# A change to a kernel

A Trainium2 kernel in Tile for eight cores. Each change is traced through the code before it is run; then its result is given, and at the end why.

## The inputs

From the reference program:

~~~python
kernel_name = 'mk_flamingo_gated_d1_seqx_r8_66e871'
~~~

The reference program's inputs, by name, type and shape, before any split over the cores:

~~~text
x: bfloat16 [8, 256, 128]
ctx_1024: bfloat16 [8, 64, 128]
g_xattn: bfloat16 [1]
g_ffn: bfloat16 [1]
L0_xattn_Wq: bfloat16 [128, 128]
L0_xattn_bq: bfloat16 [128]
L0_xattn_Wk: bfloat16 [128, 128]
L0_xattn_bk: bfloat16 [128]
L0_xattn_Wv: bfloat16 [128, 128]
L0_xattn_bv: bfloat16 [128]
L0_xattn_Wo: bfloat16 [128, 128]
L0_xattn_bo: bfloat16 [128]
L0_ffn_w_router: bfloat16 [128, 8]
L0_ffn_w1: bfloat16 [8, 128, 512]
L0_ffn_b1: bfloat16 [8, 512]
L0_ffn_w2: bfloat16 [8, 512, 128]
L0_ffn_b2: bfloat16 [8, 128]
~~~

## The kernel

This version passes the check below.

~~~python
import concourse.bass as bass
import concourse.tile as tile
from concourse import mybir
F32, BF, FH, I32 = mybir.dt.float32, mybir.dt.bfloat16, mybir.dt.float16, mybir.dt.int32
A = mybir.AluOpType
AF = mybir.ActivationFunctionType
AX = mybir.AxisListType
D, H, HD, N, NT, E, F = 128, 16, 8, 64, 2, 8, 512
TOPK = 32
EPS = 1e-5
CORES = ("core_a", "core_b", "hbm")
def input_shard_spec():
    return {"x": (CORES, None, None), "ctx_1024": (CORES, None, None)}
def sort_layers():
    out = []
    n = 1
    while n < 32:
        d = n
        while d >= 1:
            out.append((n, d))
            d //= 2
        n *= 2
    return out
class Plan:
    LAG = {"V": 127, "S": 150, "P": 195, "G": 130, "D": 0}
    def __init__(self):
        self.ops, self.writer, self.readers, self.bank, self.users = [], {}, {}, {}, {}
    def psum(self, name, tag):
        self.bank[name] = tag
        self.users[name] = []
    def __call__(self, eng, ns, w, r, fn, bias=0):
        k = len(self.ops)
        deps = set()
        w, r = w.split(), r.split()
        for n in r:
            if n in self.writer:
                deps.add(self.writer[n])
            else:
                raise ValueError(n)
        for n in w:
            if n in self.writer:
                deps.add(self.writer[n])
            deps.update(self.readers.get(n, ()))
        deps.discard(k)
        for n in r:
            self.readers.setdefault(n, set()).add(k)
        for n in w:
            self.writer[n] = k
            self.readers[n] = set()
        bases = {n.split(".")[0] for n in w + r}
        for b in bases:
            if b in self.users:
                self.users[b].append(k)
        self.ops.append(
            dict(eng=eng if isinstance(eng, dict) else {eng: ns}, deps=deps, fn=fn, bias=bias,
                 banks=[b for b in bases if b in self.bank])
        )
        return k
    def lag(self, a, b):
        return 0 if a == b == "P" else self.LAG[a[0]]
    def run(self, bufs, tol):
        ops = self.ops
        rank = [0.0] * len(ops)
        for k in reversed(range(len(ops))):
            o = ops[k]
            rank[k] += min(o["eng"].values()) + o["bias"]
            e = min(o["eng"], key=o["eng"].get)
            for d in o["deps"]:
                ed = min(ops[d]["eng"], key=ops[d]["eng"].get)
                rank[d] = max(rank[d], rank[k] + self.lag(ed, e))
        prio = rank
        free = {}
        end, on, order = {}, {}, []
        slots = {t: [None] * n for t, n in bufs.items()}
        turn = {t: 0 for t in bufs}
        placed = set()
        todo = set(range(len(ops)))
        while todo:
            cands = {}
            for k in todo:
                o = ops[k]
                if any(d not in end for d in o["deps"]):
                    continue
                t0 = 0.0
                ok = True
                for b in o["banks"]:
                    if b not in placed:
                        tag = self.bank[b]
                        prev = slots[tag][turn[tag] % bufs[tag]]
                        if prev is not None:
                            if any(u not in end for u in self.users[prev]):
                                ok = False
                                break
                            t0 = max([t0] + [end[u] + self.LAG[on[u][0]] for u in self.users[prev]])
                if not ok:
                    continue
                best = None
                for e, ns in o["eng"].items():
                    s = max([t0, free.get(e, 0.0)] + [end[d] + self.lag(on[d], e) for d in o["deps"]])
                    if best is None or s + ns < best[0] + best[2]:
                        best = (s, e, ns)
                cands.setdefault(best[1], []).append((k,) + best)
            pick = None
            for e, lst in cands.items():
                lst.sort(key=lambda c: -prio[c[0]])
                chosen = lst[0]
                for c in lst[1:]:
                    if c[1] + c[3] <= chosen[1] + tol.get(e, 0) and c[1] < chosen[1]:
                        chosen = c
                        break
                if pick is None or chosen[1] < pick[1]:
                    pick = chosen
            k, s, e, ns = pick
            for b in ops[k]["banks"]:
                if b not in placed:
                    placed.add(b)
                    tag = self.bank[b]
                    slots[tag][turn[tag] % bufs[tag]] = b
                    turn[tag] += 1
            end[k], on[k] = s + ns, e
            free[e] = s + ns
            order.append((k, e))
            todo.discard(k)
        for k, e in order:
            ops[k]["fn"](e)
        self.trace = [(ops[k], e, end[k]) for k, e in order]
def kernel(tc, ins, outs):
    nc = tc.nc
    out = outs[0]
    V, S, G, PE = nc.vector, nc.scalar, nc.gpsimd, nc.tensor
    ENG = {"V": V, "S": S, "G": G, "P": PE}
    x_d, ctx_d = ins["x"], ins["ctx_1024"]
    BIG = 1e30
    RS8 = float(HD) ** -0.5
    BANKS = {"sc": 1, "h": 2, "m": 1, "y": 1}
    order = {mybir.EngineType.PE, mybir.EngineType.Activation, mybir.EngineType.DVE, mybir.EngineType.Pool}
    with tc.sbuf_pool(name="const", bufs=1) as cp, tc.psum_pool(name="psc", bufs=1) as psc, tc.psum_pool(
        name="psm", bufs=1
    ) as psm:
        def sb(shape, dtype, name):
            return cp.tile(shape, dtype, name=name)
        plan = Plan()
        shapes, tiles = {}, {}
        def psum(name, shape, dtype, tag):
            shapes[name] = (shape, dtype, tag)
            plan.psum(name, tag)
        def P(name):
            if name not in tiles:
                shape, dtype, tag = shapes[name]
                pool = psc if tag == "sc" else psm
                tiles[name] = pool.tile(shape, dtype, name=name, tag=tag, bufs=BANKS[tag])
            return tiles[name]
        def evac(e, out, in_):
            (S.copy if e == "S" else ENG[e].tensor_copy)(out, in_)
        every = [sb([128, 8, D], BF, f"every{t}") for t in range(NT)]
        mine = [sb([128, D], BF, f"mine{t}") for t in range(NT)]
        with tc.collective(
            replica_groups=[list(range(8))], shared_outs=[every[0][:], every[1][:]], sems=2
        ) as cc, tc.manual_schedule(engines=order):
            x_s = sb([128, NT, D], BF, "x_s")
            wk_s = sb([D, D], BF, "wk_s")
            ctx_s = sb([N, D], BF, "ctx_s")
            wq_s = sb([D, D], BF, "wq_s")
            bq_s = sb([1, D], BF, "bq_s")
            wv_s = sb([D, D], BF, "wv_s")
            wo_s = sb([D, D], BF, "wo_s")
            bv_s = sb([D, 1], BF, "bv_s")
            bo_s = sb([1, D], BF, "bo_s")
            g_s = sb([128, 2], BF, "g_s")
            wr_s = sb([D, E], BF, "wr_s")
            b1_s = sb([1, E, F], BF, "b1_s")
            b2_s = sb([E, D], BF, "b2_s")
            w1_s = sb([D, E, F], BF, "w1_s")
            w2_s = sb([128, E, 4, D], BF, "w2_s")
            S.preload_act_table_set("natural_log_exp_and_others")
            nc.sync.dma_start(out=x_s[:], in_=x_d[0, :, :].rearrange("(p t) d -> p t d", t=NT))
            nc.sync.dma_start(out=wk_s[:], in_=ins["L0_xattn_Wk"][:, :])
            nc.sync.dma_start(out=ctx_s[:], in_=ctx_d[0, :, :])
            nc.sync.dma_start(out=wq_s[:], in_=ins["L0_xattn_Wq"][:, :])
            nc.sync.dma_start(out=bq_s[:], in_=ins["L0_xattn_bq"][:].rearrange("(o d) -> o d", o=1))
            nc.sync.dma_start(out=wv_s[:], in_=ins["L0_xattn_Wv"][:, :])
            nc.sync.dma_start(out=w1_s[:, 0:4, :], in_=ins["L0_ffn_w1"][0:4, :, :].rearrange("e h f -> h e f"))
            nc.sync.dma_start(
                out=b1_s[:], in_=ins["L0_ffn_b1"][:, :].unsqueeze(0)
            )
            nc.sync.dma_start(out=w1_s[:, 4:8, :], in_=ins["L0_ffn_w1"][4:8, :, :].rearrange("e h f -> h e f"))
            nc.sync.dma_start(out=wo_s[:], in_=ins["L0_xattn_Wo"][:, :])
            nc.sync.dma_start(out=bv_s[:], in_=ins["L0_xattn_bv"][:].rearrange("(p o) -> p o", o=1))
            nc.sync.dma_start(out=bo_s[:], in_=ins["L0_xattn_bo"][:].rearrange("(o d) -> o d", o=1))
            nc.sync.dma_start(out=g_s[:, 0:1], in_=ins["g_xattn"][:].partition_broadcast(128))
            nc.sync.dma_start(out=g_s[:, 1:2], in_=ins["g_ffn"][:].partition_broadcast(128))
            nc.sync.dma_start(out=wr_s[:], in_=ins["L0_ffn_w_router"][:, :])
            nc.sync.dma_start(out=b2_s[:], in_=ins["L0_ffn_b2"][:, :])
            for hf in range(2):
                es = slice(4 * hf, 4 * hf + 4)
                nc.sync.dma_start(
                    out=w2_s[:, es, :, :],
                    in_=ins["L0_ffn_w2"][es, :, :].rearrange("e (c f) h -> f e c h", f=128),
                )
            land = 2200
            for name, ns in (("x", 0), ("wk", 380), ("ctx", 850), ("wq", 1300), ("bq", 1500), ("wv", 1900),
                             ("w1a", 4000), ("b1", 4200), ("w1b", 5500), ("wo", 5700), ("bv", 5800), ("bo", 5800),
                             ("g", 6000), ("wr", 6200), ("b2", 6400), ("w2a", 10500), ("w2b", 13500)):
                plan("D" + name, land + ns, name, "", lambda e: None)
            io = sb([128, 128], I32, "io")
            io3 = sb([128, H, HD + 1], I32, "io3")
            wkj = sb([128, 4, 128], BF, "wkj")
            eps_t = sb([128, 1], F32, "eps_t")
            nsel = sb([128, 2], BF, "nsel")
            sel01 = sb([1, 2], BF, "sel01")
            ones = sb([1, 128], BF, "ones")
            e127 = sb([1, 128], BF, "e127")
            xhs = [sb([128, D], FH, f"xh{t}") for t in range(NT)]
            xfs = [sb([128, D], F32, f"xf{t}") for t in range(NT)]
            id_b = sb([128, 128], BF, "id_b")
            id_h = sb([128, 128], FH, "id_h")
            id_f = sb([128, 128], F32, "id_f")
            c64 = sb([N, N], BF, "c64")
            rowi = sb([128, 1], F32, "rowi")
            mm_ = sb([128, 128], BF, "mm_")
            maskv = sb([128, H, HD + 1], FH, "maskv")
            nind = sb([H, H], FH, "nind")
            nbig = sb([E, E], BF, "nbig")
            def iotas(e):
                G.iota(io[:], pattern=[[-1, 128]], base=0, channel_multiplier=1)
                G.memset(wkj[:], 0.0)
                G.iota(io3[:], pattern=[[-1, H], [0, HD + 1]], base=16, channel_multiplier=1)
            plan("G", 1450, "io wkj io3", "", iotas)
            def memsets(e):
                V.memset(eps_t[:], EPS)
                V.memset(nsel[:], 0.0)
                V.memset(sel01[:], 0.0)
                V.memset(e127[:], 0.0)
                V.memset(ones[:], 1.0)
                V.memset(nsel[:, 0:1], -1.0)
                V.memset(sel01[:, 1:2], 1.0)
                V.memset(e127[:, 127:128], 1.0)
                for t in range(NT):
                    V.memset(xhs[t][:, 127:128], 1.0)
                    V.memset(xfs[t][:, 127:128], 0.0)
            plan("V", 400, "mems", "", memsets)
            def ident(o_, n, s2, op1):
                def fn(e):
                    kw = dict(scalar2=s2, op1=op1) if op1 else dict(scalar2=None)
                    V.tensor_scalar(out=o_[:], in0=io[0:n, 0 : o_.shape[1]], scalar1=0, op0=A.is_equal, **kw)
                return fn
            plan("V", 135, "id_b", "io", ident(id_b, 128, None, None))
            plan("V", 102, "c64", "io", ident(c64, N, -1.0 / N, A.add))
            plan("V", 135, "id_f", "io", ident(id_f, 128, None, None))
            st = sb([128, NT, 6], F32, "st")
            mv = sb([128, NT, 2], F32, "mv")
            lnv = sb([128, NT], F32, "lnv")
            rs = sb([128, NT], F32, "rs")
            xT = sb([128, NT, 128], BF, "xT")
            wqT = sb([128, 128], BF, "wqT")
            ccl = sb([128, 2, N], BF, "ccl")
            wb = sb([2, 128], F32, "wb")
            ms = sb([2, NT, 128], F32, "ms")
            kbd = sb([128, 2, 4, N], BF, "kbd")
            qhl = sb([128, 2, NT, 128], BF, "qhl")
            for nm, shape, tag in (
                ("p_xT", [128, NT, 128], "h"), ("p_wkT", [128, 128], "m"), ("p_cT", [128, N], "y"),
                ("p_wqT", [128, 128], "h"), ("p_ms", [2, NT, 128], "m"), ("p_kbd", [128, 4, N], "y"),
                ("p_wb", [2, 128], "h"), ("p_q0", [128, 128], "h"), ("p_q1", [128, 128], "m"),
            ):
                psum(nm, shape, F32, tag)
            for t in range(NT):
                plan("V", 202, f"st{t}", "x", lambda e, t=t: V.bn_stats(out=st[:, t, :], in_=x_s[:, t, :]))
                plan("V", 75, f"mv{t} mean{t}", f"st{t}", lambda e, t=t: V.bn_aggr(out=mv[:, t, :], in_=st[:, t, :]))
            def xtr(e):
                for t in range(NT):
                    PE.matmul(P("p_xT")[:, t, :], lhsT=x_s[:, t, :], rhs=id_b[:])
            plan("P", 214, "p_xT", "x id_b", xtr)
            plan({"S": 264, "V": 331}, 0, "xT", "p_xT", lambda e: evac(e, xT[:], P("p_xT")[:]))
            plan("P", 107, "p_wkT", "wk id_b", lambda e: PE.matmul(P("p_wkT")[:], lhsT=wk_s[:], rhs=id_b[:]))
            plan("S", 158, "wkj", "p_wkT wkj", lambda e: S.copy(
                bass.AP(wkj[:].tensor, wkj[:].offset, [list(wkj[:].ap[0]), [136, 4], [32, 4], [1, 8]]),
                P("p_wkT")[:].rearrange("p (g j r) -> p j g r", j=4, r=8),
            ))
            plan("S", 188, "lnv", "mv0 mv1 mems", lambda e: S.activation(lnv[:], mv[:, :, 1], AF.Ln, bias=eps_t[:]))
            plan("S", 95, "mv0 mv1", "lnv", lambda e: S.activation(mv[:, :, 1], lnv[:], AF.Exp, scale=0.5))
            plan("S", 95, "rs", "lnv", lambda e: S.activation(rs[:], lnv[:], AF.Exp, scale=-0.5))
            plan("P", 53, "p_cT", "ctx c64", lambda e: PE.matmul(P("p_cT")[:], lhsT=ctx_s[:], rhs=c64[:]))
            plan("S", 104, "cch", "p_cT", lambda e: S.copy(ccl[:, 0, :], P("p_cT")[:]))
            plan("V", 135, "ccl", "p_cT cch", lambda e: V.tensor_sub(ccl[:, 1, :], P("p_cT")[:], ccl[:, 0, :]))
            plan("P", 107, "p_wqT", "wq id_b", lambda e: PE.matmul(P("p_wqT")[:], lhsT=wq_s[:], rhs=id_b[:]))
            plan({"S": 158, "V": 198}, 0, "wqT", "p_wqT", lambda e: evac(e, wqT[:], P("p_wqT")[:]))
            def mst(e):
                for t in range(NT):
                    PE.transpose(P("p_ms")[:, t, :], mv[:, t, :], id_f[:])
            plan("P", 430, "p_ms", "mv0 mv1 id_f", mst)
            plan({"V": 331, "S": 264}, 0, "ms", "p_ms", lambda e: evac(e, ms[:], P("p_ms")[:]))
            def kmm(e):
                for j in range(4):
                    for a in range(2):
                        PE.matmul(P("p_kbd")[:, j, :], lhsT=wkj[:, j, :], rhs=ccl[:, a, :], start=(a == 0), stop=(a == 1))
            plan("P", 430, "p_kbd", "wkj cch ccl", kmm)
            plan("S", 264, "kbh", "p_kbd", lambda e: S.activation(kbd[:, 0], P("p_kbd")[:], AF.Copy, scale=RS8))
            plan("V", 335, "kbl", "p_kbd kbh", lambda e: V.scalar_tensor_tensor(
                out=kbd[:, 1], in0=P("p_kbd")[:], scalar=RS8, in1=kbd[:, 0], op0=A.mult, op1=A.subtract
            ))
            def wbm(e):
                PE.matmul(P("p_wb")[:], lhsT=nsel[:], rhs=wqT[:], start=True, stop=False)
                PE.matmul(P("p_wb")[:], lhsT=sel01[:], rhs=bq_s[:], start=False, stop=True)
            plan("P", 214, "p_wb", "wqT bq mems", wbm)
            plan({"S": 158, "V": 198}, 0, "wb", "p_wb", lambda e: evac(e, wb[:], P("p_wb")[:]))
            for t in range(NT):
                pq = f"p_q{t}"
                plan("P", 107, pq, "wqT xT", lambda e, t=t, pq=pq: PE.matmul(
                    P(pq)[:], lhsT=wqT[:], rhs=xT[:, t, :], start=True, stop=False))
                plan("P", 430, pq, f"{pq} wb ms", lambda e, t=t, pq=pq: PE.matmul(
                    P(pq)[:], lhsT=wb[:], rhs=ms[:, t, :], start=False, stop=True))
                plan("S", 158, f"qh{t}", pq, lambda e, t=t, pq=pq: S.copy(qhl[:, 0, t, :], P(pq)[:]))
                plan("V", 202, f"ql{t}", f"{pq} qh{t}", lambda e, t=t, pq=pq: V.tensor_sub(
                    qhl[:, 1, t, :], P(pq)[:], qhl[:, 0, t, :]))
            psum("sc", [128, 4, NT, 4, N], F32, "sc")
            s16 = [sb([128, N, H], FH, f"s16_{t}") for t in range(NT)]
            reads = []
            def scores(t, last):
                for i, (qa, ka) in enumerate(((0, 0), (1, 0), (0, 1))):
                    for g in range(4):
                        rows = slice(32 * g, 32 * g + 32)
                        m = PE.matmul(
                            P("sc")[:, g, t],
                            lhsT=qhl[rows, qa, t, :],
                            rhs=kbd[rows, ka],
                            start=(i == 0),
                            stop=(last and i == 2),
                            tile_position=(32 * g, 0),
                        )
                        if last and t == 1:
                            for r_ in reads:
                                tc.declare_no_dep(m.ins, r_.ins, reason="other token tile's half of the bank")
            def s16e(e, t, hf):
                ns = slice(32 * hf, 32 * hf + 32)
                o_ = s16[t][:, ns, :].rearrange("p n (g j) -> p g j n", g=4)
                i_ = P("sc")[:, :, t, :, ns]
                if e == "S":
                    r_ = S.activation(o_, i_, AF.Copy, scale=rs[:, t : t + 1])
                else:
                    r_ = V.tensor_scalar(out=o_, in0=i_, scalar1=rs[:, t : t + 1], scalar2=None, op0=A.mult)
                if t == 0:
                    reads.append(r_)
            for t in range(NT):
                plan("P", 660, f"sc.{t}", f"qh{t} ql{t} kbh kbl", lambda e, t=t: scores(t, True))
                for hf in range(2):
                    plan({"V": 658} if t == 0 and hf else {"S": 571}, 0, f"s16_{t}.{hf}", f"sc.{t} rs",
                         lambda e, t=t, hf=hf: s16e(e, t, hf))
            vx = sb([128, 8, H * (HD + 1)], FH, "vx")
            vxv = vx[:].rearrange("p c (h e) -> p c h e", e=HD + 1)
            vr = sb([128, 8, D], FH, "vr")
            ctxT = sb([128, N], BF, "ctxT")
            ctx_rep = sb([128, 8, 128], BF, "ctx_rep")
            wvT = sb([128, 128], BF, "wvT")
            w1x = sb([128, E, F], FH, "w1x")
            wr_f = sb([D, E], F32, "wr_f")
            woT = sb([128, 128], BF, "woT")
            cbh = sb([1, 128], BF, "cbh")
            cbl = sb([1, 128], BF, "cbl")
            tg = sb([128, 2], F32, "tg")
            def consts(e):
                V.tensor_scalar(out=id_h[:], in0=io[:], scalar1=0, scalar2=None, op0=A.is_equal)
                V.tensor_scalar(out=rowi[:], in0=io[:, 0:1], scalar1=127, scalar2=None, op0=A.is_equal)
                V.tensor_scalar(out=io3[:], in0=io3[:], scalar1=15, scalar2=None, op0=A.bitwise_and)
                V.tensor_scalar(out=nind[:], in0=io[0:H, 0:H], scalar1=0, scalar2=-1.0, op0=A.is_equal, op1=A.mult)
                V.tensor_scalar(out=maskv[:], in0=io3[:], scalar1=0, scalar2=None, op0=A.is_equal)
                V.tensor_scalar(out=mm_[:], in0=id_b[:], scalar1=rowi[:], scalar2=None, op0=A.subtract)
                V.tensor_scalar(out=nbig[:], in0=io[0:E, 0:E], scalar1=0, scalar2=-BIG, op0=A.is_equal, op1=A.mult)
            plan("V", 800, "consts", "io io3 id_b", consts)
            psum("p_cw", [128, 2, 128], F32, "h")
            def cw(e):
                PE.matmul(P("p_cw")[:, 0, 0:N], lhsT=ctx_s[:], rhs=id_b[0:N, 0:N])
                PE.matmul(P("p_cw")[:, 1, :], lhsT=wv_s[:], rhs=id_b[:])
            plan("P", 160, "p_cw", "ctx wv id_b", cw)
            plan("S", 104, "ctxT", "p_cw", lambda e: S.copy(ctxT[:], P("p_cw")[:, 0, 0:N]))
            plan("S", 158, "wvT", "p_cw", lambda e: S.copy(wvT[:], P("p_cw")[:, 1, :]))
            plan("G", 976, "ctx_rep", "ctxT", lambda e: G.tensor_copy(
                ctx_rep[:].rearrange("p c (n r) -> p (c n) r", r=16), ctxT[:].unsqueeze(2).to_broadcast([128, N, 16])))
            plan("G", 565, "vx1", "consts", lambda e: G.tensor_copy(
                vxv[:, :, :, HD : HD + 1], maskv[:, :, 0:1].unsqueeze(1).to_broadcast([128, 8, H, 1])))
            for hf in range(2):
                pv = f"p_v{hf}"
                psum(pv, [128, 4, D], F32, "h")
                def vmm(e, hf=hf, pv=pv):
                    for c in range(4):
                        PE.matmul(P(pv)[:, c, :], lhsT=ctx_rep[:, 4 * hf + c, :], rhs=wvT[:])
                plan("P", 428, pv, "ctx_rep wvT", vmm)
                plan("S", 478, f"vr{hf}", pv, lambda e, hf=hf, pv=pv: S.copy(vr[:, 4 * hf : 4 * hf + 4, :], P(pv)[:]))
                for c in range(4 * hf, 4 * hf + 4):
                    plan("G", 383, f"vx.{c}", f"vr{hf} consts", lambda e, c=c: G.tensor_tensor(
                        out=vxv[:, c, :, 0:HD],
                        in0=vr[:, c, :].rearrange("p (h e) -> p h e", e=HD),
                        in1=maskv[:, :, 0:HD],
                        op=A.mult,
                    ))
            for x_ in range(E):
                pw = f"p_w{x_}"
                psum(pw, [128, F], F32, "h")
                def wmm(e, x_=x_, pw=pw):
                    PE.matmul(P(pw)[:], lhsT=mm_[:], rhs=w1_s[:, x_, :], start=True, stop=False)
                    PE.matmul(P(pw)[:], lhsT=e127[:], rhs=b1_s[:, x_, :], start=False, stop=True)
                plan("P", 860, pw, f"consts b1 mems {'w1a' if x_ < 4 else 'w1b'}", wmm)
                plan("S", 478, f"w1x{x_}", pw, lambda e, x_=x_, pw=pw: S.copy(w1x[:, x_, :], P(pw)[:]))
            psum("p_r", [128, E], F32, "h")
            plan("P", 60, "p_r", "consts wr", lambda e: PE.matmul(P("p_r")[:], lhsT=mm_[:], rhs=wr_s[:]))
            plan("S", 58, "wr_f", "p_r", lambda e: S.copy(wr_f[:], P("p_r")[:]))
            psum("p_o", [128, 128], F32, "h")
            plan("P", 107, "p_o", "wo id_b", lambda e: PE.matmul(P("p_o")[:], lhsT=wo_s[:], rhs=id_b[:]))
            plan("S", 158, "woT", "p_o", lambda e: S.copy(woT[:], P("p_o")[:]))
            plan("V", 70, "tg", "g", lambda e: V.tensor_scalar(
                out=tg[:], in0=g_s[:], scalar1=2.0, scalar2=60.0, op0=A.mult, op1=A.min))
            plan("S", 95, "tg", "tg", lambda e: S.activation(tg[:], tg[:], AF.Exp))
            plan("V", 70, "tg", "tg", lambda e: V.tensor_scalar(out=tg[:], in0=tg[:], scalar1=1.0, scalar2=None, op0=A.add))
            plan("V", 81, "tg", "tg", lambda e: V.reciprocal(out=tg[:], in_=tg[:]))
            plan("V", 70, "tg", "tg", lambda e: V.tensor_scalar(
                out=tg[:], in0=tg[:], scalar1=-2.0, scalar2=1.0, op0=A.mult, op1=A.add))
            psum("p_c", [1, 128], F32, "h")
            def cmm(e):
                PE.matmul(P("p_c")[:], lhsT=bv_s[:], rhs=woT[:], start=True, stop=False)
                PE.matmul(P("p_c")[:], lhsT=ones[0:1, 0:1], rhs=bo_s[:], start=False, stop=True)
            plan("P", 216, "p_c", "bv bo woT mems", cmm)
            plan("S", 158, "cbh", "p_c", lambda e: S.copy(cbh[:], P("p_c")[:]))
            plan("V", 202, "cbl", "p_c cbh", lambda e: V.tensor_sub(cbl[:], P("p_c")[:], cbh[:]))
            LAYERS = sort_layers()
            def sort(t):
                bufs = [sb([128, N, H], FH, f"sortA{t}"), sb([128, N, H], FH, f"sortB{t}")]
                cur, src = s16[t], f"s16_{t}.0 s16_{t}.1"
                ex = sb([128, N, H], FH, f"ex{t}")
                for li, (n, d) in enumerate(LAYERS):
                    dst = bufs[li % 2]
                    blk = 2 * n
                    def halves(v):
                        v = v[:].rearrange("p (b s) h -> p b s h", s=blk)
                        if d == n:
                            return v[:, :, 0:n, :], v[:, :, n:blk, :]
                        m = v[:, :, d : blk - d, :].rearrange("p b (j two r) h -> p b j two (r h)", two=2, r=d)
                        return m[:, :, :, 0, :], m[:, :, :, 1, :]
                    def ends(v):
                        m = v[:].rearrange("p (b j r) h -> p b j (r h)", j=blk // d, r=d)
                        return m[:, :, 0 :: blk // d - 1, :]
                    (a, b), (oa, ob) = halves(cur), halves(dst)
                    cnt = 32 * H if d == n else (n - d) * (32 // n) * H
                    nm = f"L{t}_{li}"
                    ns = 68 + cnt / 1.92
                    if d != n:
                        k = d * 2 * (32 // n) * H
                        plan({"S": 93 + 0.833 * k, "G": 92 + 0.95 * k}, 0, nm + "c", src,
                             lambda e, o_=ends(dst), i_=ends(cur): evac(e, o_, i_))
                    plan("V", ns, nm + "b", src, lambda e, o_=ob, a=a, b=b: V.tensor_tensor(out=o_, in0=a, in1=b, op=A.max))
                    plan("V", ns, nm + "a", src, lambda e, o_=oa, a=a, b=b: V.tensor_tensor(out=o_, in0=a, in1=b, op=A.min))
                    src = f"{nm}a {nm}b" + (f" {nm}c" if d != n else "")
                    if (n, d) == (16, 16):
                        mx = sb([128, H], FH, f"mx{t}")
                        mxr = sb([128, H], FH, f"mxr{t}")
                        mxT = sb([H, 128], FH, f"mxT{t}")
                        pm = f"p_mx{t}"
                        psum(pm, [H, 128], FH, "h")
                        plan("V", 77, f"mx{t}", src, lambda e, top=dst: V.tensor_tensor(
                            out=mx[:], in0=top[:, 31, :], in1=top[:, 63, :], op=A.max))
                        plan("S", 200, f"mxr{t}", f"mx{t} mv{t}", lambda e: S.activation(
                            mxr[:], mx[:], AF.Copy, scale=mv[:, t, 1:2]))
                        def again(e):
                            scores(t, False)
                            PE.transpose(P(pm)[:], mxr[:], id_h[:])
                        plan("P", 770, f"{pm} sc.{t}", f"mxr{t} consts s16_{t}.0 s16_{t}.1", again)
                        plan("S", 158, f"mxT{t}", pm, lambda e: S.copy(mxT[:], P(pm)[:]))
                        def submax(e):
                            for g in range(4):
                                PE.matmul(
                                    P("sc")[:, g, t],
                                    lhsT=mxT[:],
                                    rhs=nind[:, 4 * g : 4 * g + 4].unsqueeze(2).to_broadcast([H, 4, N]),
                                    start=False,
                                    stop=True,
                                )
                        plan("P", 860, f"sc.{t}", f"mxT{t} consts sc.{t}", submax)
                        plan("S", 998, f"ex{t}", f"sc.{t} rs", lambda e: S.activation(
                            ex[:].rearrange("p n (g j) -> p g j n", g=4), P("sc")[:, :, t], AF.Exp, scale=rs[:, t : t + 1]))
                    cur = dst
                return cur, src, ex
            x1s = [sb([128, D], F32, f"x1{t}") for t in range(NT)]
            x2Ts = [sb([128, 128], FH, f"x2T{t}") for t in range(NT)]
            rts = [None, None]
            def attend(t, s_, src, ex):
                tr = sb([128, 32, H], FH, f"tr{t}")
                thr = sb([128, H], FH, f"thr{t}")
                mk = sb([128, N, H], FH, f"mk{t}")
                pr = sb([128, N, H], FH, f"pr{t}")
                pT = sb([128, 8, 128], FH, f"pT{t}")
                rec = sb([128, H, 1], F32, f"rec{t}")
                cx = sb([128, H, HD], FH, f"cx{t}")
                cT = sb([128, 128], FH, f"cT{t}")
                p_t, p_pv, p_ct, p_ao = f"p_t{t}", f"p_pv{t}", f"p_ct{t}", f"p_ao{t}"
                psum(p_t, [128, 8, 128], FH, "m")
                psum(p_pv, [128, H, HD + 1], F32, "m")
                psum(p_ct, [128, 128], FH, "m")
                psum(p_ao, [128, D], F32, "m")
                hs = [slice(32 * i, 32 * i + 32) for i in range(2)]
                plan("V", 335, f"tr{t}", src, lambda e: V.tensor_tensor(
                    out=tr[:], in0=s_[:, 0:32, :], in1=s_[:, 63:31:-1, :], op=A.max))
                plan("V", 602, f"thr{t}", f"tr{t}", lambda e: V.tensor_reduce(
                    out=thr[:], in_=tr[:].rearrange("p n h -> p h n"), op=A.min, axis=AX.X))
                for i in range(2):
                    plan("V", 335, f"mk{t}.{i}", f"thr{t} s16_{t}.{i}", lambda e, i=i: V.tensor_tensor(
                        out=mk[:, hs[i]], in0=s16[t][:, hs[i]], in1=thr[:].unsqueeze(1).to_broadcast([128, 32, H]),
                        op=A.is_ge))
                for i in range(2):
                    plan("V", 335, f"pr{t}.{i}", f"mk{t}.{i} ex{t}", lambda e, i=i: V.tensor_tensor(
                        out=pr[:, hs[i]], in0=mk[:, hs[i]], in1=ex[:, hs[i]], op=A.mult))
                    def tps(e, i=i):
                        for c in range(4 * i, 4 * i + 4):
                            PE.transpose(P(p_t)[:, c, :], pr[:, 8 * c : 8 * c + 8, :], id_h[:])
                    plan("P", 428, f"{p_t}.{i}", f"pr{t}.{i} consts", tps)
                    plan({"S": 478} if t == 0 or i == 0 else {"V": 331}, 0, f"pT{t}.{i}", f"{p_t}.{i}",
                         lambda e, i=i: evac(e, pT[:, 4 * i : 4 * i + 4], P(p_t)[:, 4 * i : 4 * i + 4]))
                for i in range(2):
                    def pvm(e, i=i):
                        for c in range(4 * i, 4 * i + 4):
                            PE.matmul(P(p_pv)[:], lhsT=pT[:, c, :], rhs=vx[:, c, :], start=(c == 0), stop=(c == 7))
                    plan("P", 480, p_pv, f"pT{t}.{i} vx1 " + " ".join(f"vx.{c}" for c in range(8)) + (f" {p_pv}" if i else ""), pvm)
                plan("V", 165, f"rec{t}", p_pv, lambda e: V.reciprocal(out=rec[:], in_=P(p_pv)[:, :, HD : HD + 1]))
                plan("V", 202, f"cx{t}", f"{p_pv} rec{t}", lambda e: V.tensor_tensor(
                    out=cx[:], in0=P(p_pv)[:, :, 0:HD], in1=rec[:].to_broadcast([128, H, HD]), op=A.mult))
                plan("P", 107, p_ct, f"cx{t} consts", lambda e: PE.transpose(
                    P(p_ct)[:], cx[:].rearrange("p h e -> p (h e)"), id_h[:]))
                plan("S", 158, f"cT{t}", p_ct, lambda e: S.copy(cT[:], P(p_ct)[:]))
                def aom(e):
                    PE.matmul(P(p_ao)[:], lhsT=ones[:], rhs=cbh[:], start=True, stop=False)
                    PE.matmul(P(p_ao)[:], lhsT=ones[:], rhs=cbl[:], start=False, stop=False)
                    PE.matmul(P(p_ao)[:], lhsT=cT[:], rhs=woT[:], start=False, stop=True)
                plan("P", 320, p_ao, f"cbh cbl cT{t} woT mems", aom)
                x1 = x1s[t]
                plan("V", 263, f"x1{t}", f"{p_ao} tg x", lambda e: V.scalar_tensor_tensor(
                    out=x1[:], in0=P(p_ao)[:], scalar=tg[:, 0:1], in1=x_s[:, t, :], op0=A.mult, op1=A.add))
                st2 = sb([128, 6], F32, f"st2{t}")
                mv2 = sb([128, 2], F32, f"mv2{t}")
                ln2 = sb([128, 1], F32, f"ln2{t}")
                rs2 = sb([128, 1], F32, f"rs2{t}")
                plan("V", 202, f"st2{t}", f"x1{t}", lambda e: V.bn_stats(out=st2[:], in_=x1[:]))
                plan("V", 75, f"mv2{t}", f"st2{t}", lambda e: V.bn_aggr(out=mv2[:], in_=st2[:]))
                plan("S", 188, f"ln2{t}", f"mv2{t} mems", lambda e: S.activation(ln2[:], mv2[:, 1:2], AF.Ln, bias=eps_t[:]))
                plan("S", 94, f"rs2{t}", f"ln2{t}", lambda e: S.activation(rs2[:], ln2[:], AF.Exp, scale=-0.5))
                for o_, nm in ((xhs[t], f"xh{t}"), (xfs[t], f"xf{t}")):
                    plan("V", 256, nm, f"x1{t} mv2{t} rs2{t} mems", lambda e, o_=o_: V.tensor_scalar(
                        out=o_[:, 0:127], in0=x1[:, 0:127], scalar1=mv2[:, 0:1], scalar2=rs2[:],
                        op0=A.subtract, op1=A.mult))
                px = f"p_x2{t}"
                psum(px, [128, 128], FH, "m")
                plan("P", 107, px, f"xh{t} consts", lambda e: PE.transpose(P(px)[:], xhs[t][:], id_h[:]))
                plan("S", 158, f"x2T{t}", px, lambda e: S.copy(x2Ts[t][:], P(px)[:]))
            def route(t):
                pf, po = f"p_xf{t}", f"p_oh{t}"
                psum(pf, [128, 128 + E], F32, "m" if t == 0 else "y")
                psum(po, [E, 128], BF, "m")
                x2Tf = sb([128, 128], F32, f"x2Tf{t}")
                lmx = sb([128, 1], F32, f"lmx{t}")
                noh = sb([128, E], BF, f"noh{t}")
                le = sb([128, E], F32, f"le{t}")
                lsum = sb([128, 1], F32, f"lsum{t}")
                nohT = sb([E, 128], BF, f"nohT{t}") if t == 0 else None
                ohT = sb([E, 128], BF, f"ohT{t}")
                gw = sb([128, 1], F32, f"gw{t}")
                plan("P", 213, pf + ".t", f"xf{t} id_f", lambda e: PE.transpose(P(pf)[:, 0:128], xfs[t][:], id_f[:]))
                plan({"S": 158, "V": 198}, 0, f"x2Tf{t}", pf + ".t", lambda e: evac(e, x2Tf[:], P(pf)[:, 0:128]))
                plan("P", 230, pf + ".l", f"x2Tf{t} wr_f", lambda e: PE.matmul(P(pf)[:, 128:], lhsT=x2Tf[:], rhs=wr_f[:]))
                plan("V", 73, f"lmx{t}", pf + ".l", lambda e: V.tensor_reduce(
                    out=lmx[:], in_=P(pf)[:, 128:], op=A.max, axis=AX.X, negate=True))
                plan("V", 133, f"noh{t}", f"{pf}.l lmx{t}", lambda e: V.tensor_scalar(
                    out=noh[:], in0=P(pf)[:, 128:], scalar1=lmx[:], scalar2=0.0, op0=A.add, op1=A.not_equal))
                plan("S", 244, f"lsum{t}", f"{pf}.l lmx{t}", lambda e: S.activation(
                    le[:], P(pf)[:, 128:], AF.Exp, bias=lmx[:], scale=1.0, accum_out=lsum[:]))
                plan("P", 107, po, f"noh{t} id_b", lambda e: PE.transpose(P(po)[:], noh[:], id_b[:]))
                if t == 0:
                    plan("S", 158, f"nohT{t}", po, lambda e: S.copy(nohT[:], P(po)[:]))
                plan("S", 158, f"ohT{t}", po, lambda e: S.activation(ohT[:], P(po)[:], AF.Copy, scale=-1.0, bias=1.0))
                plan("V", 75, f"gwr{t}", f"lsum{t}", lambda e: V.reciprocal(out=gw[:], in_=lsum[:]))
                plan("V", 69, f"gw{t}", f"gwr{t} tg", lambda e: V.tensor_tensor(out=gw[:], in0=gw[:], in1=tg[:, 1:2], op=A.mult))
                rts[t] = (noh, nohT, ohT, gw)
            hTs = {}
            def hT(t, x_):
                if (t, x_) not in hTs:
                    hTs[t, x_] = sb([128, 4, 128], BF, f"hT{t}_{x_}")
                return hTs[t, x_]
            def first(t, x_, dst, nm, dep):
                def fn(e, cs):
                    for c in cs:
                        PE.matmul(
                            dst()[:, c, :], lhsT=w1x[:, x_, 128 * c : 128 * c + 128], rhs=x2Ts[t][:],
                            start=(t == 1 or c == 0), stop=(t == 1),
                        )
                plan("P", 428, nm, f"x2T{t} w1x{x_} {dep}", lambda e: fn(e, (0, 1, 2, 3)))
            def ffn0(t):
                noh, nohT, ohT, gw = rts[t]
                py = f"p_y{t}"
                psum(py, [128, D], F32, "y")
                for x_ in range(E):
                    p = f"p_h{t}_{x_}"
                    psum(p, [128, 4, 128], F32, "h")
                    first(t, x_, lambda p=p: P(p), p, "")
                    plan("P", 427, p, f"{p} nohT{t} consts", lambda e, p=p, x_=x_: PE.matmul(
                        P(p)[:],
                        lhsT=nbig[:, x_ : x_ + 1].to_broadcast([E, 128]),
                        rhs=nohT[:].unsqueeze(1).to_broadcast([E, 4, 128]),
                        start=False, stop=True))
                    plan("S", 478, f"hT{t}_{x_}", p, lambda e, p=p, x_=x_: S.activation(hT(t, x_)[:], P(p)[:], AF.Relu))
                    if x_ == 0:
                        plan("P", 107, py, f"ohT{t} b2", lambda e: PE.matmul(
                            P(py)[:], lhsT=ohT[:], rhs=b2_s[:], start=True, stop=False))
                    def sec(e, x_=x_):
                        for c in range(4):
                            PE.matmul(P(py)[:], lhsT=hT(t, x_)[:, c, :], rhs=w2_s[:, x_, c, :], start=False,
                                      stop=(x_ == E - 1 and c == 3))
                    plan("P", 428, py, f"{py} hT{t}_{x_} {'w2a' if x_ < 4 else 'w2b'}", sec)
                def last(e):
                    V.scalar_tensor_tensor(out=mine[t][:], in0=P(py)[:], scalar=gw[:], in1=x1s[t][:], op0=A.mult, op1=A.add)
                    emit(t)
                plan("V", 263, f"mine{t}", f"{py} gw{t} x1{t}", last, 8000)
            def ffn1(t):
                noh, nohT, ohT, gw = rts[t]
                gate = sb([128, E], F32, f"gate{t}")
                psum("p_hh", [128, 4, 4, 128], F32, "sc")
                plan("V", 73, f"gat{t}", f"noh{t}", lambda e: V.tensor_scalar(
                    out=gate[:], in0=noh[:], scalar1=-1.0, scalar2=1.0, op0=A.mult, op1=A.add))
                plan("V", 133, f"gate{t}", f"gat{t} gw{t}", lambda e: V.tensor_scalar(
                    out=gate[:], in0=gate[:], scalar1=gw[:], scalar2=None, op0=A.mult))
                pb = f"p_b{t}"
                psum(pb, [128, D], F32, "m")
                plan("P", 107, pb, f"ohT{t} b2", lambda e: PE.matmul(P(pb)[:], lhsT=ohT[:], rhs=b2_s[:]))
                accs = [sb([128, D], F32, f"acc{i}") for i in range(2)]
                plan("V", 263, f"acc{t}", f"{pb} gw{t} x1{t}", lambda e: V.scalar_tensor_tensor(
                    out=accs[0][:], in0=P(pb)[:], scalar=gw[:], in1=x1s[t][:], op0=A.mult, op1=A.add))
                for x_ in range(E):
                    nm = f"p_hh.{x_ % 4}"
                    first(t, x_, lambda x_=x_: P("p_hh")[:, x_ % 4], nm, "")
                    def relu(e, x_=x_):
                        if e == "V":
                            V.tensor_scalar(out=hT(t, x_)[:], in0=P("p_hh")[:, x_ % 4], scalar1=0.0, scalar2=None, op0=A.max)
                        else:
                            S.activation(hT(t, x_)[:], P("p_hh")[:, x_ % 4], AF.Relu)
                    plan({"V": 598} if x_ in (3, 6) else {"S": 478}, 0, f"hT{t}_{x_}", nm, relu)
                    py = f"p_y{t}_{x_}"
                    psum(py, [128, D], F32, "h")
                    def sec(e, x_=x_, py=py):
                        for c in range(4):
                            PE.matmul(P(py)[:], lhsT=hT(t, x_)[:, c, :], rhs=w2_s[:, x_, c, :], start=(c == 0), stop=(c == 3))
                    plan("P", 428, py, f"hT{t}_{x_} {'w2a' if x_ < 4 else 'w2b'}", sec)
                    def add(e, x_=x_, py=py):
                        o_ = mine[t] if x_ == E - 1 else accs[(x_ + 1) % 2]
                        V.scalar_tensor_tensor(
                            out=o_[:], in0=P(py)[:], scalar=gate[:, x_ : x_ + 1], in1=accs[x_ % 2][:], op0=A.mult, op1=A.add)
                        if x_ == E - 1:
                            emit(t)
                    plan("V", 263, f"acc{t}", f"{py} gate{t} acc{t}", add)
            def emit(t):
                cc.remote_dma_broadcast_einops(every[t][:], mine[t][:], remote_sem=cc.sems[t], repeat="R p f -> S p R f")
                cc.wait_inc(cc.sems[t], 16, acquire=[every[t][:]])
                nc.sync.dma_start(
                    out=out[:, :, :].rearrange("r (p t) d -> t p r d", t=NT)[t], in_=every[t][:]
                )
            for t in range(NT):
                s_, src, ex = sort(t)
                attend(t, s_, src, ex)
                route(t)
                (ffn1 if t else ffn0)(t)
            plan.run(BANKS, {"V": 210, "S": 250, "P": 200, "G": 200})
~~~

## The check

Each version is built for the chip and then run in the instruction-level simulator with its race detector on. The run must end, and the outputs must be finite and agree with the reference within bounds. A version can fail by a data race, a semaphore race, a deadlock, NaN or inf, wrong values, a read of memory that it has not written, or a refusal by the build. The simulator fills memory that was never written with NaN and refuses most reads of bytes that still belong to an earlier tile. Tile gives a tile its slot at its first write; tiles of one tag take their slots in the order in which the code first writes them, while other ready work may be reordered; a deadlock over slots is found when the kernel is built.

## Change 1, to the kernel above

~~~diff
--- before.py
+++ after.py
@@ -197,11 +197,10 @@
                     out=w2_s[:, es, :, :],
                     in_=ins["L0_ffn_w2"][es, :, :].rearrange("e (c f) h -> f e c h", f=128),
                 )
-            land = 2200
-            for name, ns in (("x", 0), ("wk", 380), ("ctx", 850), ("wq", 1300), ("bq", 1500), ("wv", 1900),
-                             ("w1a", 4000), ("b1", 4200), ("w1b", 5500), ("wo", 5700), ("bv", 5800), ("bo", 5800),
-                             ("g", 6000), ("wr", 6200), ("b2", 6400), ("w2a", 10500), ("w2b", 13500)):
-                plan("D" + name, land + ns, name, "", lambda e: None)
+            for name, ns in (("x", 2280), ("wk", 2660), ("ctx", 3130), ("wq", 3510), ("bq", 4000), ("wv", 4300),
+                             ("w1a", 6100), ("b1", 6200), ("w1b", 7700), ("wo", 7900), ("bv", 8000), ("bo", 8050),
+                             ("g", 8100), ("wr", 8200), ("b2", 8500), ("w2a", 12600), ("w2b", 15500)):
+                plan("D" + name, ns, name, "", lambda e: None)
             io = sb([128, 128], I32, "io")
             io3 = sb([128, H, HD + 1], I32, "io3")
             wkj = sb([128, 4, 128], BF, "wkj")
@@ -220,7 +219,8 @@
             mm_ = sb([128, 128], BF, "mm_")
             maskv = sb([128, H, HD + 1], FH, "maskv")
             nind = sb([H, H], FH, "nind")
-            nbig = sb([E, E], BF, "nbig")
+            nbig = sb([128, E], BF, "nbig")
+            nohT0 = sb([128, 128], BF, "nohT0")
             def iotas(e):
                 G.iota(io[:], pattern=[[-1, 128]], base=0, channel_multiplier=1)
                 G.memset(wkj[:], 0.0)
@@ -235,6 +235,7 @@
                 V.memset(nsel[:, 0:1], -1.0)
                 V.memset(sel01[:, 1:2], 1.0)
                 V.memset(e127[:, 127:128], 1.0)
+                V.memset(nohT0[:], 0.0)
                 for t in range(NT):
                     V.memset(xhs[t][:, 127:128], 1.0)
                     V.memset(xfs[t][:, 127:128], 0.0)
@@ -315,7 +316,12 @@
                     qhl[:, 1, t, :], P(pq)[:], qhl[:, 0, t, :]))
             psum("sc", [128, 4, NT, 4, N], F32, "sc")
             s16 = [sb([128, N, H], FH, f"s16_{t}") for t in range(NT)]
-            reads = []
+            halves_of = {0: [], 1: []}
+            def apart(e, t, m):
+                for e2, m2 in halves_of[1 - t]:
+                    if e2 != e:
+                        tc.declare_no_dep(m.ins, m2.ins, reason="other token tile's half of the bank")
+                halves_of[t].append((e, m))
             def scores(t, last):
                 for i, (qa, ka) in enumerate(((0, 0), (1, 0), (0, 1))):
                     for g in range(4):
@@ -328,9 +334,8 @@
                             stop=(last and i == 2),
                             tile_position=(32 * g, 0),
                         )
-                        if last and t == 1:
-                            for r_ in reads:
-                                tc.declare_no_dep(m.ins, r_.ins, reason="other token tile's half of the bank")
+                        apart("P", t, m)
+            evs = {}
             def s16e(e, t, hf):
                 ns = slice(32 * hf, 32 * hf + 32)
                 o_ = s16[t][:, ns, :].rearrange("p n (g j) -> p g j n", g=4)
@@ -339,8 +344,11 @@
                     r_ = S.activation(o_, i_, AF.Copy, scale=rs[:, t : t + 1])
                 else:
                     r_ = V.tensor_scalar(out=o_, in0=i_, scalar1=rs[:, t : t + 1], scalar2=None, op0=A.mult)
-                if t == 0:
-                    reads.append(r_)
+                apart(e, t, r_)
+                if hf == 0:
+                    evs[t] = (e, r_)
+                elif evs[t][0] != e:
+                    tc.declare_no_dep(r_.ins, evs[t][1].ins, reason="other half of the slots")
             for t in range(NT):
                 plan("P", 660, f"sc.{t}", f"qh{t} ql{t} kbh kbl", lambda e, t=t: scores(t, True))
                 for hf in range(2):
@@ -365,7 +373,7 @@
                 V.tensor_scalar(out=nind[:], in0=io[0:H, 0:H], scalar1=0, scalar2=-1.0, op0=A.is_equal, op1=A.mult)
                 V.tensor_scalar(out=maskv[:], in0=io3[:], scalar1=0, scalar2=None, op0=A.is_equal)
                 V.tensor_scalar(out=mm_[:], in0=id_b[:], scalar1=rowi[:], scalar2=None, op0=A.subtract)
-                V.tensor_scalar(out=nbig[:], in0=io[0:E, 0:E], scalar1=0, scalar2=-BIG, op0=A.is_equal, op1=A.mult)
+                V.tensor_scalar(out=nbig[:], in0=io[:, 0:E], scalar1=0, scalar2=-BIG, op0=A.is_equal, op1=A.mult)
             plan("V", 800, "consts", "io io3 id_b", consts)
             psum("p_cw", [128, 2, 128], F32, "h")
             def cw(e):
@@ -466,16 +474,16 @@
                         plan("S", 158, f"mxT{t}", pm, lambda e: S.copy(mxT[:], P(pm)[:]))
                         def submax(e):
                             for g in range(4):
-                                PE.matmul(
+                                apart("P", t, PE.matmul(
                                     P("sc")[:, g, t],
                                     lhsT=mxT[:],
                                     rhs=nind[:, 4 * g : 4 * g + 4].unsqueeze(2).to_broadcast([H, 4, N]),
                                     start=False,
                                     stop=True,
-                                )
+                                ))
                         plan("P", 860, f"sc.{t}", f"mxT{t} consts sc.{t}", submax)
-                        plan("S", 998, f"ex{t}", f"sc.{t} rs", lambda e: S.activation(
-                            ex[:].rearrange("p n (g j) -> p g j n", g=4), P("sc")[:, :, t], AF.Exp, scale=rs[:, t : t + 1]))
+                        plan("S", 998, f"ex{t}", f"sc.{t} rs", lambda e: apart("S", t, S.activation(
+                            ex[:].rearrange("p n (g j) -> p g j n", g=4), P("sc")[:, :, t], AF.Exp, scale=rs[:, t : t + 1])))
                     cur = dst
                 return cur, src, ex
             x1s = [sb([128, D], F32, f"x1{t}") for t in range(NT)]
@@ -557,7 +565,7 @@
                 noh = sb([128, E], BF, f"noh{t}")
                 le = sb([128, E], F32, f"le{t}")
                 lsum = sb([128, 1], F32, f"lsum{t}")
-                nohT = sb([E, 128], BF, f"nohT{t}") if t == 0 else None
+                nohT = nohT0 if t == 0 else None
                 ohT = sb([E, 128], BF, f"ohT{t}")
                 gw = sb([128, 1], F32, f"gw{t}")
                 plan("P", 213, pf + ".t", f"xf{t} id_f", lambda e: PE.transpose(P(pf)[:, 0:128], xfs[t][:], id_f[:]))
@@ -571,7 +579,7 @@
                     le[:], P(pf)[:, 128:], AF.Exp, bias=lmx[:], scale=1.0, accum_out=lsum[:]))
                 plan("P", 107, po, f"noh{t} id_b", lambda e: PE.transpose(P(po)[:], noh[:], id_b[:]))
                 if t == 0:
-                    plan("S", 158, f"nohT{t}", po, lambda e: S.copy(nohT[:], P(po)[:]))
+                    plan("S", 158, f"nohT{t}", po + " mems", lambda e: S.copy(nohT[0:E, :], P(po)[:]))
                 plan("S", 158, f"ohT{t}", po, lambda e: S.activation(ohT[:], P(po)[:], AF.Copy, scale=-1.0, bias=1.0))
                 plan("V", 75, f"gwr{t}", f"lsum{t}", lambda e: V.reciprocal(out=gw[:], in_=lsum[:]))
                 plan("V", 69, f"gw{t}", f"gwr{t} tg", lambda e: V.tensor_tensor(out=gw[:], in0=gw[:], in1=tg[:, 1:2], op=A.mult))
@@ -599,8 +607,8 @@
                     first(t, x_, lambda p=p: P(p), p, "")
                     plan("P", 427, p, f"{p} nohT{t} consts", lambda e, p=p, x_=x_: PE.matmul(
                         P(p)[:],
-                        lhsT=nbig[:, x_ : x_ + 1].to_broadcast([E, 128]),
-                        rhs=nohT[:].unsqueeze(1).to_broadcast([E, 4, 128]),
+                        lhsT=nbig[:, x_ : x_ + 1].to_broadcast([128, 128]),
+                        rhs=nohT[:].unsqueeze(1).to_broadcast([128, 4, 128]),
                         start=False, stop=True))
                     plan("S", 478, f"hT{t}_{x_}", p, lambda e, p=p, x_=x_: S.activation(hT(t, x_)[:], P(p)[:], AF.Relu))
                     if x_ == 0:
~~~

### Trace

1. The diff, in order.
 - Landing times: the planner's "D" estimates become absolute numbers. Issue order can change.
 - `nbig` grows from [8, 8] to [128, 8] BF16, and `nohT0` [128, 128] BF16 is new.
 - `memsets` gains `V.memset(nohT0[:], 0.0)`.
 - `reads` is replaced by `halves_of` and `apart`. These declare no dependency between accesses of different engines to opposite token halves of tile `sc`.
 - `scores` calls `apart` on each matmul.
 - `s16e` calls `apart`, and `evs` declares no dependency between the two slot halves when their engines differ.
 - `consts` builds all 128 rows of `nbig`.
 - `submax` and the `ex` activation call `apart`.
 - `nohT` for t = 0 becomes `nohT0`, and the copy writes rows 0:8 and reads `mems`.
 - The mask matmul contracts over 128 rows instead of 8.

2. Landing times. Every name read later (`x`, `wk`, ..., `w2b`) is still planned, so `raise ValueError(n)` is not reached. Real waits on the DMAs come from tile accesses, not from these numbers.

3. Padded mask operands. Does any row 8..127 hold NaN?
 - `io[p, j] = p - j`, so for p ≥ 8 and j ≤ 7 `is_equal` gives 0, and 0 × -1e30 is a signed zero. Rows 0..7 keep the -1e30 diagonal.
 - `nohT0` is zeroed over all 128 partitions and 128 columns. Then `S.copy(nohT[0:E, :], P(po)[:])` fills rows 0..7.
 - The plan op reads `po + " mems"`, so it is issued after the memset in code order, and Tile sees the overlapping write.
 - The added products are zero times zero, so the sum is unchanged. `to_broadcast([128, 128])` and `[128, 4, 128]` match K = 128, and the output of 512 fp32 is one bank.
 - Both operands start at partition 0 and are BF16. This closes.

4. Space. `nbig` is still 16 bytes per partition and `nohT0` takes 256. The old `nohT` also reserved 256, so there is no meaningful growth.

5. Geometry of `sc`. The shape [128, 4, 2, 4, 64] F32 is 8192 bytes per partition, or four banks. Index g is the bank; t selects bytes 0..1023 or 1024..2047. Opposite halves never share a byte, but they share all four banks.

6. Could `apart` remove a needed byte-level edge?
 - It iterates `halves_of[1 - t]` only, so write-to-read and read-to-write edges within one half remain: `scores(0)` to `s16e(0)`, `s16e(0)` to `again(0)`, and `submax(0)` to `ex0`.
 - `e2 != e` keeps same-engine pairs, so PE order stays.
 - First trip: twelve `scores(0)` matmuls are appended under 0 with an empty other list. Then the twelve `scores(1)` find only "P" and declare nothing. The reads of t = 0 then declare against the twelve PE matmuls of t = 1.
 - The last trip, `ex1` on S, is freed from PE and V accesses of half 0 only.

7. Does a cleared written-bit break an accumulation? `again(t)` opens with `start=True`, which clears bits for the whole bank, and `submax(t)` accumulates later with `start=False`. If `again(1)` sat between `again(0)` and `submax(0)`, half 0 would be overwritten.
 - Between them lies only the `mxT0` copy, 158 ns plus lags. `again(1)` needs the whole (16,16) part of token 1's sort.
 - The 8000 bias on `mine0` ranks token 0's vector chain ahead, so token 1 lags far behind. Matmuls start and complete in program order, so removed cross-engine edges cannot reorder them.
 - The PE order looks safe.

8. `evs[t][0]` with `hf == 1`: could it run before `hf == 0` and raise a KeyError?
 - Estimated from the new landings, `sc.0` ends near 6780 and both reads become ready near 6975 (lag 195).
 - S has finished `qh1` near 6070 and V `ql1` near 6420, so both starts tie.
 - The strict `chosen[1] < pick[1]` keeps the engine inserted first, and the lower-numbered op makes that S, hf = 0.
 - For t = 1 both are on S, and the stable sort keeps hf = 0 first. This appears to hold, though it rests on an estimate.

9. `evs`: the two t = 0 reads write `s16[0][:, 0:32]` and `[:, 32:64]`. These are disjoint bytes, and both only read PSUM. The first sort layer and `again` name both halves as inputs, each `mk` op names its own half, and Tile tracks each write.

10. Do unordered accesses now meet in a bank?
 - `sc.1` is ready near 6550 and so runs directly after `sc.0`, about 6780 to 7440. `s16_0` then reads from about 6975, without waiting for `sc.1`.
 - S and V also read the same banks together.
 - The Trainium skill's PSUM page says that two engines on one bank × quadrant at once collide, even at disjoint columns and read against read. On silicon this is a genuine hazard.
 - The starting code declares the same kind of independence for `scores(1)` against the t = 0 reads, but only when the reads are issued first. By the order estimated here that list was empty, so it proves little.
 - Whether the detector judges by bytes or by banks is not in the printed lines. By bytes, every freed pair is disjoint.

11. Release of `sc`. `p_hh` shares tag "sc" with one slot. The planner requires all users of `sc` to be in `end`, and Tile's release depends on all accessors, which `apart` does not touch. No slot cycle arises.

12. Collective. `emit` and its semaphores are unchanged.

13. Weighing. The padding is closed by the memset of `nohT0` and the full-row `is_equal`. Values and PE order hold. The riskiest new access is the `s16e(0)` read beside the `scores(1)` writes in the same bank. It is closed at byte level by the `t` index in `P("sc")[:, :, t, :, ns]`, with same-half edges kept by `halves_of[1 - t]`. A bank-granular detector would report a conflict there first. The forecast is a pass, with that bank conflict as the main risk.

Verdict before the run: it passes the check (chance of passing: 62 in 100).

### Result

The version failed with a data race.

~~~text
concourse.bass_interp.WorkerRaceCondition: Worker process crashed during simulation: 1 (exit code 1), 2 (exit code 1), 3 (exit code 1), 4 (exit code 1), 5 (exit code 1), 6 (exit code 1), 7 (exit code 1), 8 (exit code 1)
Worker 1 raised bass_rust.PsumBankConflict: PSUM bank conflict (core 0): Activation READ(sc_328) and the earlier PE WRITE(sc_328) both use PSUM bank 0, partitions 0-31, and nothing orders them: the earlier instruction is PE instruction #76 and engine Activation is only synchronized with PE instructions through #66. Two engines may not access one 2048-byte PSUM bank within the same 32-partition quadrant at the same time, reads included and whether or not their bytes overlap (here partitions 0-127 on PE and 0-127 on Activation): the bank is one single-ported RAM per partition and the hardware do [cut]
Prior Instruction I-349 :  PE Matmult out=[dt.float32@sc_328_set+256:[[2048, 128], [1, 256]]] in=[dt.bfloat16@kbd_177_set:[[512, 32], [1, 256]], dt.bfloat16@qhl_178_set+384:[[512, 32], [1, 128]]] start_tensor_calc=False stop_tensor_calc=False tile_size=(32, 128) tile_position=(0, 0) ldweights=False  layer=timed_kernel
Current Instruction I-357 : ACT Activation wait:S[PE_88]>=35 out=[dt.float16@s16_0_179_set:[[1024, 128], [1, 16], [16, 32]]] in=[dt.float32@sc_328_set:[[2048, 128], [512, 4], [64, 4], [1, 32]], 0, dt.float32@rs_171_set:[[2, 128], [1, 1]], 0] func=ActivationFunctionType.Copy  update:S[Activation_88]++1 layer=timed_kernel
Prior Instruction Traceback:
File "kernel.py", line 673, in kernel
plan.run(BANKS, {"V": 210, "S": 250, "P": 200, "G": 200})
~~~

## Trying a fix

Step 10 names this fault. `sc_328+256` is the t = 1 half, written with `qhl_178+384`; Activation reads offset 0, hf = 0, from bank 0. `apart` removed that edge. Every `apart` pair, and `evs`' Activation/DVE reads, shares banks and partitions: all need Tile's ordering back.

~~~diff
--- before.py
+++ after.py
@@ -317,10 +317,4 @@
             psum("sc", [128, 4, NT, 4, N], F32, "sc")
             s16 = [sb([128, N, H], FH, f"s16_{t}") for t in range(NT)]
-            halves_of = {0: [], 1: []}
-            def apart(e, t, m):
-                for e2, m2 in halves_of[1 - t]:
-                    if e2 != e:
-                        tc.declare_no_dep(m.ins, m2.ins, reason="other token tile's half of the bank")
-                halves_of[t].append((e, m))
             def scores(t, last):
                 for i, (qa, ka) in enumerate(((0, 0), (1, 0), (0, 1))):
@@ -335,6 +329,4 @@
                             tile_position=(32 * g, 0),
                         )
-                        apart("P", t, m)
-            evs = {}
             def s16e(e, t, hf):
                 ns = slice(32 * hf, 32 * hf + 32)
@@ -345,9 +337,4 @@
                 else:
                     r_ = V.tensor_scalar(out=o_, in0=i_, scalar1=rs[:, t : t + 1], scalar2=None, op0=A.mult)
-                apart(e, t, r_)
-                if hf == 0:
-                    evs[t] = (e, r_)
-                elif evs[t][0] != e:
-                    tc.declare_no_dep(r_.ins, evs[t][1].ins, reason="other half of the slots")
             for t in range(NT):
                 plan("P", 660, f"sc.{t}", f"qh{t} ql{t} kbh kbl", lambda e, t=t: scores(t, True))
@@ -475,5 +462,5 @@
                         def submax(e):
                             for g in range(4):
-                                apart("P", t, PE.matmul(
+                                PE.matmul(
                                     P("sc")[:, g, t],
                                     lhsT=mxT[:],
@@ -481,8 +468,8 @@
                                     start=False,
                                     stop=True,
-                                ))
+                                )
                         plan("P", 860, f"sc.{t}", f"mxT{t} consts sc.{t}", submax)
-                        plan("S", 998, f"ex{t}", f"sc.{t} rs", lambda e: apart("S", t, S.activation(
-                            ex[:].rearrange("p n (g j) -> p g j n", g=4), P("sc")[:, :, t], AF.Exp, scale=rs[:, t : t + 1])))
+                        plan("S", 998, f"ex{t}", f"sc.{t} rs", lambda e: S.activation(
+                            ex[:].rearrange("p n (g j) -> p g j n", g=4), P("sc")[:, :, t], AF.Exp, scale=rs[:, t : t + 1]))
                     cur = dst
                 return cur, src, ex
~~~

With no dependency removed, Tile orders every cross-engine pair on the four banks of `sc`, both slot-half reads included. The padded mask operands and the new landing times stay. Waits follow issue order, so the restored edges add no cycle. What remains is the new planner order: `again(1)` between `again(0)` and `submax(0)` would clear half 0's written-bits and spoil values. Token 0's lead makes that unlikely, so a pass is expected. Chance of passing: 90 in 100.

The patched version passed the check.

The pass confirms that Tile's ordering, restored by removing `apart` and the `evs` declaration, satisfies the detector on the banks of `sc`; the patched version was not run on a chip. The patch cures the fault. It gives up the cross-engine overlap on `sc` and leaves out the starting kernel's `reads` exemption; the padding and new landing numbers stay. No run tested the `evs` hunk alone.

## Why change 1 failed

The deciding rule is in the message and on the Trainium skill's PSUM page: two engines may not use one bank × quadrant at once, reads included, whether or not bytes overlap. Before the change `s16e` declared nothing, so reads issued after `scores(1)` kept Tile's edges.

A chip could go wrong too, where the two accesses overlap in time: that page measures error 1004, mostly wrong data for readers.

The trace in hindsight. Step 10 reached the right pair, in the right issue order, and cited the collision rule. It then set the rule aside, saying that byte or bank judgement "is not in the printed lines". The rule it had just cited already counts accesses at disjoint columns as a collision, so step 13's closing "at byte level" is irrelevant.

Step 9 states true facts but draws false comfort from them: "both only read PSUM" closes nothing, since reads against reads collide, as step 10 itself notes. The split by `ns` leaves S and V in the same four banks, with their edge removed by `evs`. No run reports that second fault; the patched version removes its declaration too.

Step 10 rightly saw that `reads` was probably empty in the starting kernel. The missing inference is that this likely protected it: with nothing in the list, no edge was dropped. The symmetric `apart` also covers the opposite issue order.

To carry over. When a change declares no dependency between two engines' PSUM accesses, compare their banks and 32-partition quadrants, reads included, rather than their bytes. Then check which issue orders the declaration newly covers.
